# A change to a kernel

A Trainium2 kernel in raw Bass. Each change is traced through the code before it is run; then its result is given, and at the end why.

## The inputs

From the reference program:

~~~python
kernel_name = 'mk_prb_d1_jaxref_r8_150ec5'
_drawn_inputs = setup_inputs
def setup_inputs(seed: int=0):
    np.random.seed(seed)
    _w = jnp.asarray
    def _L0_attn_setup():
        import jax, jax.numpy as jnp
        import numpy as np
        B, S, D, H = (2, 128, 128, 16)
        DK = D // H
        DE = D // 8
        SCALE = 1.0 / float(np.sqrt(DK))
        def _reference_tuple_inner(X, Wq, Wk, Wv, Wo, We):
            b, s, d = X.shape
            h, dk = (H, d // H)
            ctx = X @ We.T
            influence = jnp.einsum('bqe,bke->bqk', ctx, ctx)
            def heads(W):
                return (X @ W.T).reshape(b, s, h, dk).transpose(0, 2, 1, 3)
            Q, K, V = (heads(Wq), heads(Wk), heads(Wv))
            scores = jnp.einsum('bhqd,bhkd->bhqk', Q, K) * SCALE + 0.1 * influence[:, None]
            attn = jax.nn.softmax(scores, axis=-1)
            out = jnp.einsum('bhqk,bhkd->bhqd', attn, V)
            out = out.transpose(0, 2, 1, 3).reshape(b, s, d) @ Wo.T
            return (out, attn)
        key = jax.random.key(seed)
        ks = jax.random.split(key, 6)
        p = lambda k, shape: jax.random.normal(k, shape, dtype=jnp.float32) * 0.02
        return {'X': jax.random.normal(ks[0], (B, S, D), dtype=jnp.float32), 'Wq': p(ks[1], (D, D)), 'Wk': p(ks[2], (D, D)), 'Wv': p(ks[3], (D, D)), 'Wo': p(ks[4], (D, D)), 'We': p(ks[5], (DE, D))}
    _L0_attn_in = _L0_attn_setup()
    def _L0_ffn_setup():
        import jax, jax.numpy as jnp
        import numpy as np
        NUM_EXPERTS = 8
        TOP_K = 2
        key = jax.random.key(seed)
        ks = jax.random.split(key, 6)
        B, S, D, F = (2, 256, 128, 512)
        E = NUM_EXPERTS
        sd = 1.0 / np.sqrt(D)
        sf = 1.0 / np.sqrt(F)
        return {'x': jax.random.normal(ks[0], (B, S, D), dtype=jnp.float32), 'gate_w': jax.random.normal(ks[1], (E, D), dtype=jnp.float32) * sd, 'w1': jax.random.uniform(ks[2], (F, E, D), dtype=jnp.float32, minval=-sd, maxval=sd), 'b1': jax.random.uniform(ks[3], (E, F), dtype=jnp.float32, minval=-sd, maxval=sd), 'w2': jax.random.uniform(ks[4], (D, E, F), dtype=jnp.float32, minval=-sf, maxval=sf), 'b2': jax.random.uniform(ks[5], (E, D), dtype=jnp.float32, minval=-sf, maxval=sf)}
    _L0_ffn_in = _L0_ffn_setup()
    _d = {'L0_attn_X': _L0_attn_in['X'], 'L0_attn_Wq': _L0_attn_in['Wq'], 'L0_attn_Wk': _L0_attn_in['Wk'], 'L0_attn_Wv': _L0_attn_in['Wv'], 'L0_attn_Wo': _L0_attn_in['Wo'], 'L0_attn_We': _L0_attn_in['We'], 'L0_ffn_gate_w': _L0_ffn_in['gate_w'], 'L0_ffn_w1': _L0_ffn_in['w1'], 'L0_ffn_b1': _L0_ffn_in['b1'], 'L0_ffn_w2': _L0_ffn_in['w2'], 'L0_ffn_b2': _L0_ffn_in['b2']}
    _x0 = _d['L0_attn_X']
    _d['L0_attn_X'] = jax.random.normal(jax.random.fold_in(jax.random.key(seed), 1), (32, 256, 128), dtype=_x0.dtype)
    del _x0
    return _d
def setup_inputs(seed=0):
    import zlib
    import numpy as np
    out = dict(_drawn_inputs(seed))
    spreads = {}
    factors = {'L0_attn_Wq': 8.0,
     'L0_attn_Wk': 8.0,
     'L0_attn_Wv': 8.0,
     'L0_attn_Wo': 8.0,
     'L0_attn_We': 8.0,
     'L0_ffn_b1': 6.983,
     'L0_ffn_b2': 4.924}
    for name, (base, spread) in spreads.items():
        noise = np.random.default_rng([zlib.crc32(name.encode()), seed]).standard_normal(out[name].shape)
        drawn = base * np.exp(spread * noise) if base else spread * noise
        out[name] = jnp.asarray(drawn.astype(out[name].dtype))
    for name, factor in factors.items():
        out[name] = (out[name] * factor).astype(out[name].dtype)
    return out
~~~

## The kernel

This version passes the check below. Parts that the changes do not touch are left out, as marked.

~~~python
from contextlib import ExitStack
import concourse.bass as bass
from concourse import mybir
F32 = mybir.dt.float32
F16 = mybir.dt.float16
I32 = mybir.dt.int32
U32 = mybir.dt.uint32
ALU = mybir.AluOpType
ACT = mybir.ActivationFunctionType
AX = mybir.AxisListType
P = 128
D = 128
B = 32
S = 256
H = 16
DK = D // H
DE = D // 8
NE = 8
FF = 512
FC = FF // P
NT = B * S // P
EPS = 1e-5
SLOT = 256
ET = -(-(2 * B * S) // SLOT) + NE
NA = 8
VB = 272
DIGIT = 3
ROWS = 3 * DK + 3 * DE
WCH = 1024
WS = 2.0 ** 8
FS = 2.0 ** 10
SCALE = DK ** -0.5
CTX = (0.1 / SCALE) ** 0.5
RW = 2 * D + 2
LAG = 2
START = 4
HALF = B // 2
NW = 3 * D + 32
CQ, CK, CV, CE, CG = 0, D, 2 * D, 3 * D, 3 * D + DE
TERMS = ((0, 0), (0, 1), (1, 0))
class Step:
    def __init__(self, half, r):
        self.half, self.r = half, r
    def at(self, off):
        n = self.r + off
        return 2 * self.half + n, n % 2, self.half + n // 2
def attention_flags(k, b0):
    first, last = (0, HALF - 1) if b0 == 0 else (b0, B - 1)
    ahead = {"p": 3, "l": 2, "m": 1}
    return {s: first + (ahead.get(s, 0) if b0 else 0) <= k + off <= last + (0 if b0 else ahead.get(s, 0))
            for s, off in (("p", 3), ("l", 2), ("m", 1), ("x", 0), ("o", -1), ("c", -2))}
ALL = dict.fromkeys("plmxoc", True)
def attention_steps(eng, b0, body):
    for k in range(b0 if b0 else -1, b0 + 2):
        body(Step(k // 2, k % 2), attention_flags(k, b0), k)
    with eng.Fori(b0 // 2 + 1, b0 // 2 + HALF // 2 - 2, 1) as half:
        for r in range(2):
            body(Step(half, r), ALL, None)
    for k in range(b0 + HALF - 4, b0 + HALF + 2):
        body(Step(k // 2, k % 2), attention_flags(k, b0), k)
def expert_steps(eng, body, expert_of=None):
    expert_of = expert_of or (lambda t: None)
    e = e_before = None
    for t in range(-1, ET + 1):
        e, e_before = (expert_of(t) if 0 <= t < ET else None), e
        body(t // 4, t % 4, t + 1 < ET, 0 <= t < ET, t >= 1, e, e_before)
def expert_numbers(nc, eng, words, unit):
    word = nc.values_load_multi_w_load_instructions(words[:, :], engines=[eng.engine], min_val=0, max_val=(NE ** 5 - 1) * unit,
                                                    skip_runtime_bounds_check_because="every digit was clamped to the last expert on the chip")[1]
    return lambda t: eng.snap((word[t // 4] >> (DIGIT * (t % 4))) & ((NE - 1) * unit))
def build(nc, X, Wsmall, Wo, W12, B1, B2, out):
    with ExitStack() as ctx:
        def sb(name, shape, dt):
            return ctx.enter_context(nc.sbuf_tensor(name, shape, dt))
        def sem(name):
            return ctx.enter_context(nc.semaphore(name))
        slots_x = nc.dram_tensor("slots_x", [ET * SLOT, RW // 2], F32, kind="Internal").ap()
        slots_y = nc.dram_tensor("slots_y", [ET * SLOT, D], F32, kind="Internal").ap()
        qk_dram = nc.dram_tensor("qk_dram", [2, 3 * DK, H * 2 * S], F16, kind="Internal").ap()
        ctx_dram = nc.dram_tensor("ctx_dram", [2, B // 2, 2 * DE, 6 * S], F16, kind="Internal").ap()
        x = sb("x", [P, NT, D], F32)
        rows = sb("rows", [P, NT, RW], F16)
        xT = sb("xT", [P, 2, B * S], F16)
# ... lines 84 to 86 left out
        ws = sb("ws", [P, 2, NW], F16)
# ... lines 88 to 90 left out
        A = sb("A", [P, NA, 2, S], F32)
        V = sb("V", [P, 2, 4 * VB], F32)
        O = sb("O", [P, 2, 2, S], F32)
# ... lines 94 to 102 left out
        before = sb("before", [P, P], F16)
        ones16 = sb("ones16", [P, P], F16)
        first = sb("first", [P, NE], F16)
        lower = sb("lower", [P, NE, NE], F32)
        gate_hi = sb("gate_hi", [P, 2 * NE], F16)
        cnt16 = sb("cnt16", [NT, NE], F16)
        zeros = sb("zeros", [P, RW // 2], F32)
        mean = sb("mean", [P, NT], F32)
        rstd = sb("rstd", [P, NT], F32)
        shift = sb("shift", [P, NT], F32)
# ... lines 113 to 115 left out
        picked = sb("picked", [P, NT * NE], F16)
        cnt8 = sb("cnt8", [P, 4, NE], F32)
        tile_no = sb("tile_no", [1, ET + 4], I32)
        tile_e = sb("tile_e", [1, 2, ET // 4], I32)
        slot_p = sb("slot_p", [P, 4, 2], F32)
        stats = A[:, 0, :, :].rearrange("p h s -> p (h s)")[:, 0:NT * 6].rearrange("p (t s) -> p t s", s=6)
        part_c = [A[:, NA // 2 + r, :, :].rearrange("p h s -> p (h s)").bitcast(F16).rearrange("p (a t) -> p a t", a=2) for r in range(4)]
        early = w12[:, :, :].rearrange("p a n -> p (a n)")
        taken = [0]
        def temp(n, dt=F32):
            cols = n * (2 if dt == F32 else 1)
            taken[0] += cols
            v = early[:, taken[0] - cols:taken[0]]
            return v.bitcast(F32) if dt == F32 else v
        xn32 = [temp(4 * D).rearrange("p (j d) -> p j d", d=D) for _ in range(4)]
        ws_stage = temp(NW)
        L, Dl, Ex, Ta, Tb, Tc = (temp(NT * NE).rearrange("p (t e) -> p t e", e=NE) for _ in range(6))
        sel0, sel1, score = (temp(NT * NE, F16).rearrange("p (t e) -> p t e", e=NE) for _ in range(3))
        earlier = temp(NT * NE, F16)[0:NT, :].rearrange("p (t e) -> p t e", e=NE)
        best, second, top = (temp(NT) for _ in range(3))
# ... lines 136 to 140 left out
        def carve(n, dt):
            v = free[:, at[0]:at[0] + n * (2 if dt == F32 else 1)]
            at[0] += n * (2 if dt == F32 else 1)
            return v.bitcast(F32) if dt == F32 else v
# ... lines 145 to 153 left out
        MX = [ctx.enter_context(nc.psum_tensor(f"mx{i}", [P, 1024], F32)) for i in range(2)]
        bank = [w[:, 512 * i:512 * i + 512] for w in MX for i in range(2)]
        bank += [ctx.enter_context(nc.psum_tensor(f"bank{i}", [P, 512], F32)) for i in range(4, 8)]
        EX, PV, MISC = bank[4:6], bank[6], bank[7]
        def head_values(par, c, g, i):
            at_ = VB * (2 * c + g % 2) - 16 * (g % 2) + 32 * (4 * (g // 2) + i)
            return V[:, par, at_:at_ + 32]
        s_x = [sem(f"s_x{q}") for q in range(4)]
        s_ws, s_small, s_wst, s_b2 = sem("s_ws"), sem("s_small"), sem("s_wst"), sem("s_b2")
        s_xn, s_whi, s_wlo, s_cntr, s_earlier, s_place = (sem(n) for n in ("s_xn", "s_whi", "s_wlo", "s_cntr", "s_earlier", "s_place"))
        s_pd, s_prob, s_prob1 = sem("s_pd"), sem("s_prob"), sem("s_prob1")
        s_const, s_zero, s_post = sem("s_const"), sem("s_zero"), sem("s_post")
        s_hiw, s_low = sem("s_hiw"), sem("s_low")
        s_d, s_var, s_sd, s_rstd, s_hi, s_rows, s_tr, s_xt, s_gate = (sem(n) for n in ("s_d", "s_var", "s_sd", "s_rstd", "s_hi", "s_rows", "s_tr", "s_xt", "s_gate"))
        s_sub, s_exp8, s_m, s_cnt, s_routed, s_scat = (sem(n) for n in ("s_sub", "s_exp8", "s_m", "s_cnt", "s_routed", "s_scat"))
# ... lines 169 to 180 left out
        s_cw = [sem(f"s_cw{i}") for i in range(4)]
        s_out = sem("s_out")
        block = ctx.enter_context(nc.Block())
        NCONST, NPOST, NPROB, NRANK = 27, 5, 3, 12
        NG = NT // 4
        NCH = 2 * NE * FF // WCH
        def chunk_of(s, k, first_half):
            if not first_half or (k is not None and k not in range(HALF - 4, HALF)):
                return None
            if s.r == 0:
                return s.half - 1
            return NCH - 1 if k == HALF - 1 else None
        @block.sync
        def _(sp):
            sp.dma_start(ws_stage, Wsmall).then_inc(s_ws, 16)
            for q, sm in enumerate(s_x):
                n = slice(q * NT // 4, (q + 1) * NT // 4)
# ... lines 198 to 202 left out
            def context(r):
                sp.wait_ge(s_cl, r + 1)
                for q in range(2):
                    lo, hi = (part_c[r][:, a:a + 1, q * S:(q + 1) * S] for a in range(2))
                    dst = ctx_dram[q, 4 * r:4 * r + 4].rearrange("i c (m t) -> (i c) m t", m=6)
                    sp.dma_start(dst[:, 1:5], hi.to_broadcast([P, 4, S])).then_inc(s_cw[r], 16)
                    sp.dma_start(dst[:, 0:6:5], lo.to_broadcast([P, 2, S])).then_inc(s_cw[r], 16)
            def load(half2, par2, g):
                heads = slice(8 * g, 8 * g + 8)
                c = ctx_dram[par2, half2:half2 + 1, 0:DE] if isinstance(half2, int) else ctx_dram[par2, bass.ds(half2, 1), 0:DE]
                c = c.rearrange("o c (n t) -> (o c n) t", n=3)
                sp.dma_start(stack[3 * DK:ROWS, par2, heads, :, :], c.unsqueeze(1).to_broadcast([3 * DE, 8, 2 * S])).then_inc(s_st[par2][g], 16)
                sp.wait_ge(s_wr[par2], 64 * (half2 + 1))
                sp.dma_start(stack[0:3 * DK, par2, heads, :, :], qk_dram[par2, :, 16 * g * S:16 * (g + 1) * S].rearrange("r (h c) -> r h c", h=8)).then_inc(s_st[par2][g], 16)
            def write(par3, n_hq, n_lq):
                q = qk_dram[par3]
                part = 2 * S * P
                sp.wait_ge(s_hq, n_hq)
                sp.dma_start(bass.AP(q.tensor, q.offset + part, [[2 * S, P], [S, 2], [1, S]]), hi_qk[:, :, :]).then_inc(s_wr[par3], 16)
                sp.dma_start(bass.AP(q.tensor, q.offset, [[2 * S, P], [2 * part + S, 2], [1, S]]), hi_qk[:, :, :]).then_inc(s_wr[par3], 16)
                sp.wait_ge(s_lq, n_lq)
                for side in range(2):
                    sp.dma_start(bass.AP(q.tensor, q.offset + (S if side else 2 * part), [[2 * S, P], [1, S]]), lo_qk[:, side, :]).then_inc(s_wr[par3], 16)
# ... lines 226 to 233 left out
            def shift_rows(a, b1_, par1):
                sp.wait_ge(s_mt, 2 * b1_ + a + 1)
                for c in range(2):
                    sp.dma_start(stack[ROWS:ROWS + 1, par1, 8 * a:8 * a + 8, 0, c * P:(c + 1) * P], mT[8 * c:8 * c + 8, par1, a, :]).then_inc(s_mr[par1][a], 16)
# ... lines 238 to 285 left out
            def store(n, buf):
                sp.wait_ge(s_yp, n + 1)
                dst = ys[n] if isinstance(n, int) else ys[bass.ds(n, 1)].rearrange("n p s d -> (n p) s d")
                sp.dma_start(dst, ye[buf]).then_inc(s_ys[buf], 16)
# ... lines 290 to 308 left out
        def _(pool):
            c = [0]
            def const(ins, wait=False):
                c[0] += 1
                ins.then_inc(s_const, 1)
                if wait:
                    pool.wait_ge(s_const, c[0])
            const(pool.memset(zeros[:, :], 0.0))
            const(pool.memset(ident[:, :], 0.0))
            const(pool.memset(ident16[:, :], 0.0))
            const(pool.memset(before[:, :], 1.0))
            const(pool.memset(ones16[:, :], 1.0), wait=True)
            for m in (ident, ident16):
                const(pool.affine_select(out=m[:, :], in_=m[:, :], compare_op=ALU.not_equal, fill=1.0, base=0,
                                         pattern=[[-1, P]], channel_multiplier=1))
            const(pool.affine_select(out=before[:, :], in_=before[:, :], compare_op=ALU.is_gt, fill=0.0, base=0,
                                     pattern=[[1, P]], channel_multiplier=-1))
            const(pool.iota(tile_no[:, :], pattern=[[1, ET + 4]], base=0, channel_multiplier=0))
            const(pool.memset(gate_hi[:, :], 0.0))
            const(pool.memset(lower[:, :, :], 0.0), wait=True)
            for e in range(NE):
                const(pool.memset(first[:, e:e + 1], float(NE - e)))
            for e in range(1, NE):
                const(pool.memset(lower[:, e, 0:e], 1.0))
            const(pool.memset(cnt8[:, :, :], 0.0), wait=True)
            assert c[0] == NCONST
            for par in range(2):
# ... lines 336 to 340 left out
            for par in range(2):
                ins = pool.memset(V[:, par, :].rearrange("p (n j) -> p n j", n=4)[:, :, 0:256].rearrange("p n (j d) -> p n j d", d=32)[:, :, :, DK:DK + 1], 1.0)
            ins.then_inc(s_post, 1)
            chain = [0]
            def link(ins):
                chain[0] += 1
                ins.then_inc(s_pd, 1)
                pool.wait_ge(s_pd, chain[0])
            def sum_experts(out_, v, into):
                link(pool.tensor_tensor(into[:, :, 0:4], v[:, :, 0:4], v[:, :, 4:8], ALU.add))
                link(pool.tensor_tensor(into[:, :, 0:2], into[:, :, 0:2], into[:, :, 2:4], ALU.add))
                link(pool.tensor_tensor(out_, into[:, :, 0], into[:, :, 1], ALU.add))
            for g in range(NG):
                if g % (NG // 2) == 0:
                    pool.wait_ge(s_rstd, 2 * g // NG + 1)
                if g >= 4:
                    pool.wait_ge(s_rows, g - 3)
                for j in range(4):
                    t = 4 * g + j
                    ins = pool.tensor_scalar(xn32[g % 4][:, j, :], x[:, t, :], mean[:, t:t + 1], rstd[:, t:t + 1], ALU.subtract, ALU.mult)
                ins.then_inc(s_xn, 1)
            pool.wait_ge(s_exp8, 1)
            sum_experts(top, Ex, Ex)
            assert chain[0] == NPROB
            pool.wait_ge(s_cntr, 2)
            tiles, upto, before_, start_ = (cnt8[:, i, :] for i in range(4))
            link(pool.tensor_scalar(tiles, upto, SLOT / 2 - 0.5, 1 / SLOT, ALU.add, ALU.mult))
# ... lines 368 to 375 left out
            def places(j, into):
                link(pool.tensor_tensor(into, Ta, sel[j], ALU.mult))
                sum_experts(tmp[2 + j][:, :], into, into)
                pool.tensor_copy(pos[j][:, :], tmp[2 + j][:, :]).then_inc(s_place, 1)
                pool.wait_ge(s_place, j + 1)
# ... lines 381 to 399 left out
            for sm in s_ys:
                pool.wait_ge(sm, 16 * (ET // 4))
            for n in range(HALF):
                for m in range(8):
# ... lines 404 to 406 left out
                    if 2 * n + j:
                        pool.wait_ge(s_yg[i], 32 * n + 16 * j)
                    pool.indirect_dma_start(x[:, t, :], None, slots_y, bass.IndirectOffsetOnAxis(pos[j][:, t:t + 1], 0), compute_op=ALU.add).then_inc(s_yg[i], 16)
        @block.scalar
        def _(act):
            act.wait_ge(s_ws, 16)
            act.activation(ws[:, 0, :], ws_stage, ACT.Copy, scale=WS).then_inc(s_hiw, 1)
            act.wait_ge(s_const, NCONST)
            act.activation(gate_hi[:, 0:NE], ws_stage[:, CG:CG + NE], ACT.Copy, scale=WS).then_inc(s_hiw, 1)
            act.wait_ge(s_small, 32)
            def root(h):
                half = slice(h * NT // 2, (h + 1) * NT // 2)
                act.wait_ge(s_var, h + 1)
                act.activation(tmp[1][:, half], tmp[0][:, half], ACT.Sqrt).then_inc(s_sd, 1)
            def project_hi(b):
                act.wait_ge(s_qk, b + 1)
                if b:
                    act.wait_ge(s_wr[1 - b % 2], 64)
                act.activation(hi_qk[:, :, :].rearrange("p a t -> p (a t)"), MISC[:, :], ACT.Copy, scale=1 / WS).then_inc(s_hq, 1)
            def context_hi(r):
                act.wait_ge(s_cx, r + 1)
                act.activation(part_c[r][:, 1, :], bank[5][:, :], ACT.Copy, scale=CTX / WS).then_inc(s_ch, 1)
            root(0)
            zero_rows = slots_x.rearrange("(n p) c -> p n c", p=P)
            act.dma_start(zero_rows, zeros[:, :].unsqueeze(1).to_broadcast([P, ET * SLOT // P, RW // 2])).then_inc(s_zero, 16)
            for g in range(NG):
                act.wait_ge(s_tr, g + 1)
                for part in range(2):
                    act.activation(xT[:, part, g * 4 * P:(g + 1) * 4 * P], bank[2 * (g % 2) + part][:, :], ACT.Copy).then_inc(s_xt, 1)
                if g == 1:
                    root(1)
                if g in (3, 7):
                    project_hi(g // 4)
                if g in (6, 10, 14):
                    context_hi((g - 6) // 4)
            context_hi(3)
            act.wait_ge(s_post, NPOST)
            def attend(s, f, k, first_half=True):
                b, par, half = s.at(0)
# ... lines 446 to 449 left out
                for u in range(8):
                    g = u // 2
                    if (u == 1 and f["o"]) or (u == 5 and f["x"]):
                        bb, pp, gg = (bo, paro, 1) if u == 1 else (b, par, 0)
                        act.wait_ge(s_pv, 4 * bb + 2 * gg + 2)
                        if k is None or bb >= 2:
                            act.wait_ge(s_ot, bb - 1)
                        act.activation(O[:, pp, gg, :], PV[:, 0:S], ACT.Copy).then_inc(s_pe, 1)
                    if f["x"]:
                        for n in (2 * u, 2 * u + 1):
                            act.wait_ge(s_ex, 16 * b + n + 1)
                            if k != 0 or g >= 2:
                                act.wait_ge(s_pv, 4 * b + g - 1)
                            if k == 0 and n == NA // 2:
                                for sm in s_cw:
                                    act.wait_ge(sm, 64)
                            act.activation(A[:, n % NA, :, :].rearrange("p h s -> p (h s)"), EX[n % 2][:, :], ACT.Exp, scale=SCALE).then_inc(s_xp, 1)
                    if u == 1 and f["p"]:
                        act.wait_ge(s_qk, b3_ + 1)
                        if k is None or b3_ >= 1:
                            act.wait_ge(s_wr[1 - par3], 64 * (s.at(2)[2] + 1))
                        act.activation(hi_qk[:, :, :].rearrange("p a t -> p (a t)"), MISC[:, :], ACT.Copy, scale=1 / WS).then_inc(s_hq, 1)
                    if k == -1 and u == 5:
                        act.wait_ge(s_sub, 1)
                        act.activation(Ex, Dl, ACT.Exp, scale=1 / WS).then_inc(s_exp8, 1)
                        act.wait_ge(s_sub, 2)
                        act.activation(second, second, ACT.Exp, scale=1 / WS).then_inc(s_exp8, 1)
                    if u == 3 and f["m"]:
                        act.wait_ge(s_v, b1_ + 1)
                        if k is None or b1_ >= 2:
                            act.wait_ge(s_pv, 4 * b1_ - 4)
                        act.activation(V[:, par1, :].rearrange("p (n j) -> p n j", n=4)[:, :, 0:256].rearrange("p n (j d) -> p n j d", d=32)[:, :, :, 0:DK],
                                       MISC[:, 0:S].rearrange("p (n j d) -> p n j d", n=4, d=DK), ACT.Copy, scale=1 / WS).then_inc(s_vc, 1)
                    if u == 6 and ch is not None:
                        act.wait_ge(s_wst, 16 * (ch + 1))
                        dst = w12[:, 0, ch * WCH:(ch + 1) * WCH] if isinstance(ch, int) else w12[:, 0, bass.ds(ch * WCH, WCH)]
                        act.activation(dst, w_stage[:, :], ACT.Copy, scale=FS).then_inc(s_whi, 1)
                    if u == 7 and f["o"]:
                        act.wait_ge(s_oT, bo + 1)
                        if k is None or bo >= 1:
                            act.wait_ge(s_wo, bo)
                        act.activation(oT[:, :], MISC[:, 0:2 * P], ACT.Copy).then_inc(s_oTe, 1)
                if k == 1:
                    act.wait_ge(s_routed, 1)
                    act.wait_ge(s_place, 2)
            attention_steps(act, 0, attend)
            def weigh(n, buf):
                act.wait_ge(s_sp, n + 1)
                act.wait_ge(s_fy, n + 1)
                for h in range(2):
                    ins = act.activation(ye[buf][:, h, :], ye[buf][:, h, :], ACT.Copy, scale=slot_p[:, buf, h:h + 1])
                ins.then_inc(s_yp, 1)
            def expert(quad, r, a, b, c, e, e_before):
                t = 4 * quad + r
# ... lines 504 to 517 left out
        def _(dve):
            chain = [0]
            def link(ins, n=1):
                chain[0] += n
                ins.then_inc(s_d, 1)
                dve.wait_ge(s_d, chain[0])
            def then(ins):
                chain[0] += 1
                ins.then_inc(s_d, 1)
            dve.wait_ge(s_hiw, 1)
            dve.scalar_tensor_tensor(out=ws[:, 1, :], in0=ws_stage, scalar=WS, in1=ws[:, 0, :], op0=ALU.mult, op1=ALU.subtract).then_inc(s_low, 1)
            flat = lambda v: v.rearrange("p t e -> p (t e)")
            def measure(q):
                dve.wait_ge(s_x[q], 16)
                for t in range(q * NT // 4, (q + 1) * NT // 4):
                    ins = dve.bn_stats(stats[:, t, :], x[:, t, :])
                then(ins)
            def spread(h):
                half = slice(h * NT // 2, (h + 1) * NT // 2)
                st = stats[:, half, :]
                t0, t1, t2, t3 = (t[:, half] for t in tmp)
                dve.wait_ge(s_d, chain[0])
                for out_, a, b_, op in ((t1, st[:, :, 1], st[:, :, 4], ALU.add), (t2, st[:, :, 1], st[:, :, 4], ALU.subtract), (t3, st[:, :, 2], st[:, :, 5], ALU.add)):
                    ins = dve.tensor_tensor(out_, a, b_, op)
                link(ins)
                dve.tensor_scalar(mean[:, half], t1, 0.5, None, ALU.mult)
                dve.tensor_tensor(t2, t2, t2, ALU.mult)
                link(dve.tensor_scalar(t3, t3, 1.0 / D, EPS, ALU.mult, ALU.add))
                dve.scalar_tensor_tensor(out=t0, in0=t2, scalar=0.25, in1=t3, op0=ALU.mult, op1=ALU.add).then_inc(s_var, 1)
                dve.wait_ge(s_var, h + 1)
            def scale(h):
                half = slice(h * NT // 2, (h + 1) * NT // 2)
                t0, t1, t2, t3 = (t[:, half] for t in tmp)
                dve.wait_ge(s_sd, h + 1)
                link(dve.reciprocal(t2, t1))
                link(dve.tensor_tensor(t3, t2, t2, ALU.mult))
                link(dve.tensor_tensor(t3, t3, t0, ALU.mult))
                link(dve.tensor_scalar(t3, t3, -0.5, 1.5, ALU.mult, ALU.add))
                dve.tensor_tensor(rstd[:, half], t2, t3, ALU.mult).then_inc(s_rstd, 1)
            def split(g):
                tiles = slice(4 * g, 4 * g + 4)
                dve.wait_ge(s_xn, g + 1)
                dve.tensor_copy(rows[:, tiles, 2:2 + D], xn32[g % 4]).then_inc(s_hi, 1)
                dve.wait_ge(s_hi, g + 1)
                dve.tensor_tensor(rows[:, tiles, 2 + D:RW], xn32[g % 4], rows[:, tiles, 2:2 + D], ALU.subtract).then_inc(s_rows, 1)
            def project_lo(b):
                dve.wait_ge(s_hq, b + 1)
                if b:
                    dve.wait_ge(s_wr[1 - b % 2], 64)
                dve.scalar_tensor_tensor(out=lo_qk[:, :, :].rearrange("p a t -> p (a t)"), in0=MISC[:, :], scalar=1 / WS,
                                         in1=hi_qk[:, :, :].rearrange("p a t -> p (a t)"), op0=ALU.mult, op1=ALU.subtract).then_inc(s_lq, 1)
            def context_lo(r):
                dve.wait_ge(s_ch, r + 1)
                dve.scalar_tensor_tensor(out=part_c[r][:, 0, :], in0=bank[5][:, :], scalar=CTX / WS,
                                         in1=part_c[r][:, 1, :], op0=ALU.mult, op1=ALU.subtract).then_inc(s_cl, 1)
            measure(0)
            measure(1)
            spread(0)
            measure(2)
            scale(0)
            measure(3)
            spread(1)
            split(0)
            split(1)
            scale(1)
            for g in range(2, NG):
                split(g)
                if g in (5, 9):
                    project_lo((g - 5) // 4)
                if g in (8, 12):
                    context_lo((g - 8) // 4)
            context_lo(2)
            context_lo(3)
            each = lambda v: v.unsqueeze(2).to_broadcast([P, NT, NE])
            def route():
                dve.wait_ge(s_gate, NG)
                for h in range(2):
                    logits = bank[(4, 6)[h]][:, :].rearrange("p (t a e) -> p t a e", a=2, e=NE)
                    then(dve.tensor_copy(Tb[:, h * NT // 2:(h + 1) * NT // 2, :], logits[:, :, 1, :]))
                dve.wait_ge(s_d, chain[0])
                for h in range(2):
                    half = slice(h * NT // 2, (h + 1) * NT // 2)
                    logits = bank[(4, 6)[h]][:, :].rearrange("p (t a e) -> p t a e", a=2, e=NE)
                    then(dve.tensor_tensor(L[:, half, :], Tb[:, half, :], logits[:, :, 0, :], ALU.add))
                dve.wait_ge(s_d, chain[0])
                link(dve.tensor_reduce(best, L, AX.X, ALU.max))
                dve.tensor_tensor(Dl, L, each(best), ALU.subtract).then_inc(s_sub, 1)
                dve.wait_ge(s_sub, 1)
                weight = first[:, :].unsqueeze(1).to_broadcast([P, NT, NE])
                link(dve.scalar_tensor_tensor(out=score, in0=Dl, scalar=0.0, in1=weight, op0=ALU.is_equal, op1=ALU.mult))
                link(dve.tensor_reduce(best, score, AX.X, ALU.max))
                link(dve.tensor_tensor(sel0, score, each(best), ALU.is_equal))
                link(dve.scalar_tensor_tensor(out=L, in0=sel0, scalar=-3.0e38, in1=Dl, op0=ALU.mult, op1=ALU.add))
                dve.tensor_reduce(second, L, AX.X, ALU.max).then_inc(s_d, 1)
                chain[0] += 1
                dve.wait_ge(s_d, chain[0])
                dve.tensor_tensor(Tb, L, each(second), ALU.subtract).then_inc(s_sub, 1)
                dve.wait_ge(s_sub, 2)
                link(dve.scalar_tensor_tensor(out=score, in0=Tb, scalar=0.0, in1=weight, op0=ALU.is_equal, op1=ALU.mult))
                link(dve.tensor_reduce(best, score, AX.X, ALU.max))
                link(dve.tensor_tensor(sel1, score, each(best), ALU.is_equal))
                dve.tensor_tensor(picked[:, :], flat(sel0), flat(sel1), ALU.add).then_inc(s_m, 1)
            def prefix():
                dve.wait_ge(s_cnt, 1)
                counts = MISC[0:NT, 0:NE]
                dve.tensor_copy(cnt16[:, :], counts).then_inc(s_earlier, 1)
                dve.tensor_tensor(earlier, before[0:NT, 0:NT].unsqueeze(2).to_broadcast([NT, NT, NE]), counts.unsqueeze(1).to_broadcast([NT, NT, NE]), ALU.mult).then_inc(s_earlier, 1)
            def counted():
                dve.wait_ge(s_cnt, 2)
                dve.tensor_copy(flat(Ta), MISC[:, :]).then_inc(s_cntr, 1)
                dve.tensor_copy(cnt8[:, 1, :], PV[:, S:S + NE]).then_inc(s_cntr, 1)
            def probs():
                dve.wait_ge(s_pd, NPROB)
                dve.wait_ge(s_exp8, 2)
                link(dve.reciprocal(tmp[1][:, :], top))
                then(dve.tensor_tensor(prob[:, :], second, tmp[1][:, :], ALU.mult))
                dve.tensor_copy(rows_p, tmp[1][:, :]).then_inc(s_prob, 1)
            def table():
# ... lines 636 to 651 left out
                link(dve.tensor_scalar(tile_e[:, 0, :], word, float(FF), None, ALU.mult))
                dve.tensor_scalar(tile_e[:, 1, :], word, float(FC), None, ALU.mult).then_inc(s_routed, 1)
            pieces = table()
            c_rd = 0
            def attend(s, f, k, first_half=True):
                b, par, half = s.at(0)
                b1_, par1, half1 = s.at(1)
                ch = chunk_of(s, k, first_half)
                for u in range(8):
                    if k == -1 and u == 3:
                        route()
                    if k == -1 and u == 6:
                        prefix()
                    if k == 0 and u == 0:
# ... lines 666 to 741 left out
        def _(pe):
            pe.wait_ge(s_const, NCONST)
            pe.wait_ge(s_low, 1)
            def xcols(part, b, n=S, o=0):
                return xT[:, part, b * S + o:b * S + o + n] if isinstance(b, int) else xT[:, part, bass.ds(b * S + o, n)]
            def project(b):
                for side, col in ((0, CQ), (1, CK)):
                    for n, (pa, pb) in enumerate(TERMS):
                        mm = pe.matmul(MISC[:, side * S:(side + 1) * S], ws[:, pa, col:col + D], xcols(pb, b), start=(n == 0), stop=(n == 2))
                mm.then_inc(s_qk, 1)
            def context(r):
                if r:
                    pe.wait_ge(s_cl, r)
                for q in range(2):
                    for n, (pa, pb) in enumerate(TERMS):
                        for i in range(4):
                            mm = pe.matmul(bank[5][32 * i:32 * i + 32, q * S:(q + 1) * S], ws[:, pa, CE:CE + 32], xcols(pb, 8 * r + 2 * i + q), start=(n == 0), stop=(n == 2))
                mm.then_inc(s_cx, 1)
            pe.wait_ge(s_hiw, 2)
            for g in range(NG + 2):
                if g < NG:
                    pe.wait_ge(s_rows, g + 1)
                    if g >= 2:
                        pe.wait_ge(s_xt, 2 * g - 2)
                    for part in range(2):
                        for j in range(4):
                            mm = pe.matmul(bank[2 * (g % 2) + part][:, j * P:(j + 1) * P], rows[:, 4 * g + j, 2 + part * D:2 + (part + 1) * D], ident16[:, :], start=True, stop=True)
                    mm.then_inc(s_tr, 1)
                if g >= 2:
                    pe.wait_ge(s_xt, 2 * g - 2)
                    for t in range(4 * g - 8, 4 * g - 4):
                        out_ = bank[4 if t < NT // 2 else 6][:, t % (NT // 2) * 2 * NE:(t % (NT // 2) + 1) * 2 * NE]
                        pe.matmul(out_, xT[:, 0, t * P:(t + 1) * P], ws[:, :, CG:CG + NE], start=True, stop=False)
                        mm = pe.matmul(out_, xT[:, 1, t * P:(t + 1) * P], gate_hi[:, :], start=False, stop=True)
                    mm.then_inc(s_gate, 1)
                if g in (2, 6):
                    if g == 6:
# ... lines 779 to 783 left out
                def readers(u, off, f):
                    n = lambda o: s.at(off + o)[0]
                    return {0: f["c"] and (s_acc, n(-2) + 1), 1: f["p"] and (s_lq, n(3) + 1), 3: f["m"] and (s_vc, n(1) + 1),
                            5: f["o"] and (s_on, n(-1) + 1), 7: f["o"] and (s_oTe, n(-1) + 1)}[u]
# ... lines 788 to 805 left out
            def attend(s, f, k):
# ... lines 807 to 824 left out
                for u in range(8):
# ... lines 826 to 867 left out
                    if u == 3 and f["m"]:
                        drained(3, s, f, k)
                        for q in range(2):
                            for n, (pa, pb) in enumerate(TERMS):
                                mm = pe.matmul(MISC[:, q * P:(q + 1) * P], xcols(pa, b1_, P, q * P), ws[:, pb, CV:CV + D], start=(n == 0), stop=(n == 2))
                        mm.then_inc(s_v, 1)
                    if k == -1 and u == 5:
                        pe.wait_ge(s_vc, 1)
                        pe.wait_ge(s_m, 1)
                        for e in range(NE):
                            mm = pe.matmul(MISC[0:NT, e:e + 1], picked[:, :].rearrange("p (t e) -> p t e", e=NE)[:, :, e], ones16[:, 0:1], start=True, stop=True)
                        mm.then_inc(s_cnt, 1)
                    if k == -1 and u == 7:
                        pe.wait_ge(s_earlier, 2)
                        pe.matmul(PV[:, S:S + NE], ones16[0:NT, :], cnt16[:, :], start=True, stop=True)
                        pe.matmul(MISC[:, :], ones16[0:NT, :], earlier.rearrange("p t e -> p (t e)"), start=True, stop=False)
                        pe.matmul(MISC[:, :], before[:, :], picked[:, :], start=False, stop=True).then_inc(s_cnt, 1)
                    if u == 5 and f["o"]:
                        drained(5, s, f, k)
# ... lines 887 to 936 left out
def kernel(L0_attn_X, L0_attn_Wq, L0_attn_Wk, L0_attn_Wv, L0_attn_Wo, L0_attn_We, L0_ffn_gate_w, L0_ffn_w1, L0_ffn_b1, L0_ffn_w2, L0_ffn_b2):
# ... lines 938 to 955 left out
    ins = [nc.dram_tensor(n, list(a.shape), mybir.dt.from_np(a.dtype), kind="ExternalInput").ap() for n, a in arrays.items()]
    out = nc.dram_tensor("out_rows", [B * S, D], F32, kind="ExternalOutput").ap()
# ... lines 958 to 961 left out
~~~

## The check

Each version is built for the chip and then run in the instruction-level simulator with its race detector on. The run must end, and the outputs must be finite and agree with the reference within bounds. A version can fail by a data race, a semaphore race, a deadlock, NaN or inf, wrong values, a read of memory that it has not written, or a refusal by the build. The simulator fills memory that was never written with NaN and refuses most reads of bytes that still belong to an earlier tile.

## Change 1, to the kernel above

~~~diff
--- before.py
+++ after.py
@@ -33,6 +33,8 @@
 CTX = (0.1 / SCALE) ** 0.5
 RW = 2 * D + 2
 LAG = 2
+ZROWS = 9
+RANGES = ((0, 16), (16, 32), (32, 64))
 START = 4
 HALF = B // 2
 NW = 3 * D + 32
@@ -104,9 +106,8 @@
         ones16 = sb("ones16", [P, P], F16)
         first = sb("first", [P, NE], F16)
         lower = sb("lower", [P, NE, NE], F32)
-        gate_hi = sb("gate_hi", [P, 2 * NE], F16)
         cnt16 = sb("cnt16", [NT, NE], F16)
-        zeros = sb("zeros", [P, RW // 2], F32)
+        probe = sb("probe", [1, 1], F32)
         mean = sb("mean", [P, NT], F32)
         rstd = sb("rstd", [P, NT], F32)
         shift = sb("shift", [P, NT], F32)
@@ -119,6 +120,7 @@
         tile_e = sb("tile_e", [1, 2, ET // 4], I32)
         slot_p = sb("slot_p", [P, 4, 2], F32)
         stats = A[:, 0, :, :].rearrange("p h s -> p (h s)")[:, 0:NT * 6].rearrange("p (t s) -> p t s", s=6)
+        zeros = A[:, 1:NA // 2, :, :].rearrange("p n h s -> p (n h s)")[:, 0:ZROWS * RW // 2]
         part_c = [A[:, NA // 2 + r, :, :].rearrange("p h s -> p (h s)").bitcast(F16).rearrange("p (a t) -> p a t", a=2) for r in range(4)]
         early = w12[:, :, :].rearrange("p a n -> p (a n)")
         taken = [0]
@@ -160,7 +162,7 @@
             return V[:, par, at_:at_ + 32]
         s_x = [sem(f"s_x{q}") for q in range(4)]
         s_ws, s_small, s_wst, s_b2 = sem("s_ws"), sem("s_small"), sem("s_wst"), sem("s_b2")
-        s_xn, s_whi, s_wlo, s_cntr, s_earlier, s_place = (sem(n) for n in ("s_xn", "s_whi", "s_wlo", "s_cntr", "s_earlier", "s_place"))
+        s_xn, s_xa, s_whi, s_wlo, s_cntr, s_earlier, s_place = (sem(n) for n in ("s_xn", "s_xa", "s_whi", "s_wlo", "s_cntr", "s_earlier", "s_place"))
         s_pd, s_prob, s_prob1 = sem("s_pd"), sem("s_prob"), sem("s_prob1")
         s_const, s_zero, s_post = sem("s_const"), sem("s_zero"), sem("s_post")
         s_hiw, s_low = sem("s_hiw"), sem("s_low")
@@ -181,7 +183,7 @@
         s_cw = [sem(f"s_cw{i}") for i in range(4)]
         s_out = sem("s_out")
         block = ctx.enter_context(nc.Block())
-        NCONST, NPOST, NPROB, NRANK = 27, 5, 3, 12
+        NCONST, NPOST, NPROB, NRANK = 26, 5, 3, 12
         NG = NT // 4
         NCH = 2 * NE * FF // WCH
         def chunk_of(s, k, first_half):
@@ -313,7 +315,6 @@
                 ins.then_inc(s_const, 1)
                 if wait:
                     pool.wait_ge(s_const, c[0])
-            const(pool.memset(zeros[:, :], 0.0))
             const(pool.memset(ident[:, :], 0.0))
             const(pool.memset(ident16[:, :], 0.0))
             const(pool.memset(before[:, :], 1.0))
@@ -324,7 +325,7 @@
             const(pool.affine_select(out=before[:, :], in_=before[:, :], compare_op=ALU.is_gt, fill=0.0, base=0,
                                      pattern=[[1, P]], channel_multiplier=-1))
             const(pool.iota(tile_no[:, :], pattern=[[1, ET + 4]], base=0, channel_multiplier=0))
-            const(pool.memset(gate_hi[:, :], 0.0))
+            const(pool.memset(zeros, 0.0))
             const(pool.memset(lower[:, :, :], 0.0), wait=True)
             for e in range(NE):
                 const(pool.memset(first[:, e:e + 1], float(NE - e)))
@@ -351,11 +352,12 @@
                 link(pool.tensor_tensor(into[:, :, 0:2], into[:, :, 0:2], into[:, :, 2:4], ALU.add))
                 link(pool.tensor_tensor(out_, into[:, :, 0], into[:, :, 1], ALU.add))
             for g in range(NG):
-                if g % (NG // 2) == 0:
-                    pool.wait_ge(s_rstd, 2 * g // NG + 1)
+                for i, (t0, t1) in enumerate(RANGES):
+                    if 4 * g == t0:
+                        pool.wait_ge(s_rstd, i + 1)
                 if g >= 4:
                     pool.wait_ge(s_rows, g - 3)
-                for j in range(4):
+                for j in range(2):
                     t = 4 * g + j
                     ins = pool.tensor_scalar(xn32[g % 4][:, j, :], x[:, t, :], mean[:, t:t + 1], rstd[:, t:t + 1], ALU.subtract, ALU.mult)
                 ins.then_inc(s_xn, 1)
@@ -409,13 +411,13 @@
                     pool.indirect_dma_start(x[:, t, :], None, slots_y, bass.IndirectOffsetOnAxis(pos[j][:, t:t + 1], 0), compute_op=ALU.add).then_inc(s_yg[i], 16)
         @block.scalar
         def _(act):
+            act.wait_ge(s_const, 5)
+            act.activation(probe[:, :], ones16[0:1, 0:1], ACT.Sqrt)
             act.wait_ge(s_ws, 16)
             act.activation(ws[:, 0, :], ws_stage, ACT.Copy, scale=WS).then_inc(s_hiw, 1)
             act.wait_ge(s_const, NCONST)
-            act.activation(gate_hi[:, 0:NE], ws_stage[:, CG:CG + NE], ACT.Copy, scale=WS).then_inc(s_hiw, 1)
-            act.wait_ge(s_small, 32)
             def root(h):
-                half = slice(h * NT // 2, (h + 1) * NT // 2)
+                half = slice(*RANGES[h])
                 act.wait_ge(s_var, h + 1)
                 act.activation(tmp[1][:, half], tmp[0][:, half], ACT.Sqrt).then_inc(s_sd, 1)
             def project_hi(b):
@@ -426,15 +428,30 @@
             def context_hi(r):
                 act.wait_ge(s_cx, r + 1)
                 act.activation(part_c[r][:, 1, :], bank[5][:, :], ACT.Copy, scale=CTX / WS).then_inc(s_ch, 1)
+            def normalise(g):
+                for i, (t0, t1) in enumerate(RANGES):
+                    if 4 * g == t0:
+                        act.wait_ge(s_rstd, i + 1)
+                if g >= 4:
+                    act.wait_ge(s_rows, g - 3)
+                for j in (2, 3):
+                    t = 4 * g + j
+                    ins = act.activation(xn32[g % 4][:, j, :], x[:, t, :], ACT.Identity, bias=shift[:, t:t + 1], scale=rstd[:, t:t + 1])
+                ins.then_inc(s_xa, 1)
             root(0)
-            zero_rows = slots_x.rearrange("(n p) c -> p n c", p=P)
-            act.dma_start(zero_rows, zeros[:, :].unsqueeze(1).to_broadcast([P, ET * SLOT // P, RW // 2])).then_inc(s_zero, 16)
+            zero_rows = slots_x.rearrange("(p n r) c -> p n (r c)", p=P, r=ZROWS)
+            act.dma_start(zero_rows, zeros.unsqueeze(1).to_broadcast([P, ET * SLOT // (P * ZROWS), ZROWS * RW // 2])).then_inc(s_zero, 16)
+            for g in range(3):
+                normalise(g)
+            root(1)
             for g in range(NG):
+                if g + 3 < NG:
+                    normalise(g + 3)
                 act.wait_ge(s_tr, g + 1)
                 for part in range(2):
                     act.activation(xT[:, part, g * 4 * P:(g + 1) * 4 * P], bank[2 * (g % 2) + part][:, :], ACT.Copy).then_inc(s_xt, 1)
-                if g == 1:
-                    root(1)
+                if g == 3:
+                    root(2)
                 if g in (3, 7):
                     project_hi(g // 4)
                 if g in (6, 10, 14):
@@ -458,6 +475,8 @@
                     if f["x"]:
                         for n in (2 * u, 2 * u + 1):
                             act.wait_ge(s_ex, 16 * b + n + 1)
+                            if k == 0 and n == 0:
+                                act.wait_ge(s_zero, 16)
                             if k != 0 or g >= 2:
                                 act.wait_ge(s_pv, 4 * b + g - 1)
                             if k == 0 and n == NA // 2:
@@ -470,9 +489,9 @@
                             act.wait_ge(s_wr[1 - par3], 64 * (s.at(2)[2] + 1))
                         act.activation(hi_qk[:, :, :].rearrange("p a t -> p (a t)"), MISC[:, :], ACT.Copy, scale=1 / WS).then_inc(s_hq, 1)
                     if k == -1 and u == 5:
-                        act.wait_ge(s_sub, 1)
+                        act.wait_ge(s_sub, 3)
                         act.activation(Ex, Dl, ACT.Exp, scale=1 / WS).then_inc(s_exp8, 1)
-                        act.wait_ge(s_sub, 2)
+                        act.wait_ge(s_sub, 4)
                         act.activation(second, second, ACT.Exp, scale=1 / WS).then_inc(s_exp8, 1)
                     if u == 3 and f["m"]:
                         act.wait_ge(s_v, b1_ + 1)
@@ -493,6 +512,7 @@
                     act.wait_ge(s_routed, 1)
                     act.wait_ge(s_place, 2)
             attention_steps(act, 0, attend)
+            act.wait_ge(s_small, 32)
             def weigh(n, buf):
                 act.wait_ge(s_sp, n + 1)
                 act.wait_ge(s_fy, n + 1)
@@ -533,7 +553,7 @@
                     ins = dve.bn_stats(stats[:, t, :], x[:, t, :])
                 then(ins)
             def spread(h):
-                half = slice(h * NT // 2, (h + 1) * NT // 2)
+                half = slice(*RANGES[h])
                 st = stats[:, half, :]
                 t0, t1, t2, t3 = (t[:, half] for t in tmp)
                 dve.wait_ge(s_d, chain[0])
@@ -546,17 +566,19 @@
                 dve.scalar_tensor_tensor(out=t0, in0=t2, scalar=0.25, in1=t3, op0=ALU.mult, op1=ALU.add).then_inc(s_var, 1)
                 dve.wait_ge(s_var, h + 1)
             def scale(h):
-                half = slice(h * NT // 2, (h + 1) * NT // 2)
+                half = slice(*RANGES[h])
                 t0, t1, t2, t3 = (t[:, half] for t in tmp)
                 dve.wait_ge(s_sd, h + 1)
                 link(dve.reciprocal(t2, t1))
                 link(dve.tensor_tensor(t3, t2, t2, ALU.mult))
                 link(dve.tensor_tensor(t3, t3, t0, ALU.mult))
                 link(dve.tensor_scalar(t3, t3, -0.5, 1.5, ALU.mult, ALU.add))
-                dve.tensor_tensor(rstd[:, half], t2, t3, ALU.mult).then_inc(s_rstd, 1)
+                link(dve.tensor_tensor(rstd[:, half], t2, t3, ALU.mult))
+                dve.scalar_tensor_tensor(out=shift[:, half], in0=mean[:, half], scalar=-1.0, in1=rstd[:, half], op0=ALU.mult, op1=ALU.mult).then_inc(s_rstd, 1)
             def split(g):
                 tiles = slice(4 * g, 4 * g + 4)
                 dve.wait_ge(s_xn, g + 1)
+                dve.wait_ge(s_xa, g + 1)
                 dve.tensor_copy(rows[:, tiles, 2:2 + D], xn32[g % 4]).then_inc(s_hi, 1)
                 dve.wait_ge(s_hi, g + 1)
                 dve.tensor_tensor(rows[:, tiles, 2 + D:RW], xn32[g % 4], rows[:, tiles, 2:2 + D], ALU.subtract).then_inc(s_rows, 1)
@@ -570,53 +592,53 @@
                 dve.wait_ge(s_ch, r + 1)
                 dve.scalar_tensor_tensor(out=part_c[r][:, 0, :], in0=bank[5][:, :], scalar=CTX / WS,
                                          in1=part_c[r][:, 1, :], op0=ALU.mult, op1=ALU.subtract).then_inc(s_cl, 1)
+            each = lambda v, half: v[:, half].unsqueeze(2).to_broadcast([P, v[:, half].shape[1], NE])
+            def route(h):
+                half = slice(h * NT // 2, (h + 1) * NT // 2)
+                n = NT // 2
+                dve.wait_ge(s_gate, NG // 2 * (h + 1))
+                logits = bank[(4, 6)[h]][:, 0:n * NE].rearrange("p (t e) -> p t e", e=NE)
+                L_, Dl_, Tb_, score_, sel0_, sel1_ = (v[:, half, :] for v in (L, Dl, Tb, score, sel0, sel1))
+                link(dve.tensor_reduce(best[:, half], logits, AX.X, ALU.max))
+                dve.tensor_tensor(Dl_, logits, each(best, half), ALU.subtract).then_inc(s_sub, 1)
+                dve.wait_ge(s_sub, 2 * h + 1)
+                weight = first[:, :].unsqueeze(1).to_broadcast([P, n, NE])
+                link(dve.scalar_tensor_tensor(out=score_, in0=Dl_, scalar=0.0, in1=weight, op0=ALU.is_equal, op1=ALU.mult))
+                link(dve.tensor_reduce(best[:, half], score_, AX.X, ALU.max))
+                link(dve.tensor_tensor(sel0_, score_, each(best, half), ALU.is_equal))
+                link(dve.scalar_tensor_tensor(out=L_, in0=sel0_, scalar=-3.0e38, in1=Dl_, op0=ALU.mult, op1=ALU.add))
+                link(dve.tensor_reduce(second[:, half], L_, AX.X, ALU.max))
+                dve.tensor_tensor(Tb_, L_, each(second, half), ALU.subtract).then_inc(s_sub, 1)
+                dve.wait_ge(s_sub, 2 * h + 2)
+                link(dve.scalar_tensor_tensor(out=score_, in0=Tb_, scalar=0.0, in1=weight, op0=ALU.is_equal, op1=ALU.mult))
+                link(dve.tensor_reduce(best[:, half], score_, AX.X, ALU.max))
+                link(dve.tensor_tensor(sel1_, score_, each(best, half), ALU.is_equal))
+                dve.tensor_tensor(picked[:, :].rearrange("p (t e) -> p t e", e=NE)[:, half, :], sel0_, sel1_, ALU.add).then_inc(s_m, 1)
             measure(0)
+            spread(0)
+            scale(0)
             measure(1)
-            spread(0)
-            measure(2)
-            scale(0)
-            measure(3)
             spread(1)
             split(0)
+            scale(1)
             split(1)
-            scale(1)
-            for g in range(2, NG):
+            measure(2)
+            split(2)
+            split(3)
+            measure(3)
+            spread(2)
+            scale(2)
+            for g in range(4, NG):
                 split(g)
                 if g in (5, 9):
                     project_lo((g - 5) // 4)
                 if g in (8, 12):
                     context_lo((g - 8) // 4)
+                if g == 11:
+                    route(0)
             context_lo(2)
+            route(1)
             context_lo(3)
-            each = lambda v: v.unsqueeze(2).to_broadcast([P, NT, NE])
-            def route():
-                dve.wait_ge(s_gate, NG)
-                for h in range(2):
-                    logits = bank[(4, 6)[h]][:, :].rearrange("p (t a e) -> p t a e", a=2, e=NE)
-                    then(dve.tensor_copy(Tb[:, h * NT // 2:(h + 1) * NT // 2, :], logits[:, :, 1, :]))
-                dve.wait_ge(s_d, chain[0])
-                for h in range(2):
-                    half = slice(h * NT // 2, (h + 1) * NT // 2)
-                    logits = bank[(4, 6)[h]][:, :].rearrange("p (t a e) -> p t a e", a=2, e=NE)
-                    then(dve.tensor_tensor(L[:, half, :], Tb[:, half, :], logits[:, :, 0, :], ALU.add))
-                dve.wait_ge(s_d, chain[0])
-                link(dve.tensor_reduce(best, L, AX.X, ALU.max))
-                dve.tensor_tensor(Dl, L, each(best), ALU.subtract).then_inc(s_sub, 1)
-                dve.wait_ge(s_sub, 1)
-                weight = first[:, :].unsqueeze(1).to_broadcast([P, NT, NE])
-                link(dve.scalar_tensor_tensor(out=score, in0=Dl, scalar=0.0, in1=weight, op0=ALU.is_equal, op1=ALU.mult))
-                link(dve.tensor_reduce(best, score, AX.X, ALU.max))
-                link(dve.tensor_tensor(sel0, score, each(best), ALU.is_equal))
-                link(dve.scalar_tensor_tensor(out=L, in0=sel0, scalar=-3.0e38, in1=Dl, op0=ALU.mult, op1=ALU.add))
-                dve.tensor_reduce(second, L, AX.X, ALU.max).then_inc(s_d, 1)
-                chain[0] += 1
-                dve.wait_ge(s_d, chain[0])
-                dve.tensor_tensor(Tb, L, each(second), ALU.subtract).then_inc(s_sub, 1)
-                dve.wait_ge(s_sub, 2)
-                link(dve.scalar_tensor_tensor(out=score, in0=Tb, scalar=0.0, in1=weight, op0=ALU.is_equal, op1=ALU.mult))
-                link(dve.tensor_reduce(best, score, AX.X, ALU.max))
-                link(dve.tensor_tensor(sel1, score, each(best), ALU.is_equal))
-                dve.tensor_tensor(picked[:, :], flat(sel0), flat(sel1), ALU.add).then_inc(s_m, 1)
             def prefix():
                 dve.wait_ge(s_cnt, 1)
                 counts = MISC[0:NT, 0:NE]
@@ -658,8 +680,6 @@
                 b1_, par1, half1 = s.at(1)
                 ch = chunk_of(s, k, first_half)
                 for u in range(8):
-                    if k == -1 and u == 3:
-                        route()
                     if k == -1 and u == 6:
                         prefix()
                     if k == 0 and u == 0:
@@ -757,7 +777,7 @@
                         for i in range(4):
                             mm = pe.matmul(bank[5][32 * i:32 * i + 32, q * S:(q + 1) * S], ws[:, pa, CE:CE + 32], xcols(pb, 8 * r + 2 * i + q), start=(n == 0), stop=(n == 2))
                 mm.then_inc(s_cx, 1)
-            pe.wait_ge(s_hiw, 2)
+            pe.wait_ge(s_hiw, 1)
             for g in range(NG + 2):
                 if g < NG:
                     pe.wait_ge(s_rows, g + 1)
@@ -770,9 +790,8 @@
                 if g >= 2:
                     pe.wait_ge(s_xt, 2 * g - 2)
                     for t in range(4 * g - 8, 4 * g - 4):
-                        out_ = bank[4 if t < NT // 2 else 6][:, t % (NT // 2) * 2 * NE:(t % (NT // 2) + 1) * 2 * NE]
-                        pe.matmul(out_, xT[:, 0, t * P:(t + 1) * P], ws[:, :, CG:CG + NE], start=True, stop=False)
-                        mm = pe.matmul(out_, xT[:, 1, t * P:(t + 1) * P], gate_hi[:, :], start=False, stop=True)
+                        for n, (pa, pb) in enumerate(((0, 0), (0, 1), (1, 0))):
+                            mm = pe.matmul(bank[4 if t < NT // 2 else 6][:, t % (NT // 2) * NE:(t % (NT // 2) + 1) * NE], xT[:, pa, t * P:(t + 1) * P], ws[:, pb, CG:CG + NE], start=(n == 0), stop=(n == 2))
                     mm.then_inc(s_gate, 1)
                 if g in (2, 6):
                     if g == 6:
@@ -873,7 +892,7 @@
                         mm.then_inc(s_v, 1)
                     if k == -1 and u == 5:
                         pe.wait_ge(s_vc, 1)
-                        pe.wait_ge(s_m, 1)
+                        pe.wait_ge(s_m, 2)
                         for e in range(NE):
                             mm = pe.matmul(MISC[0:NT, e:e + 1], picked[:, :].rearrange("p (t e) -> p t e", e=NE)[:, :, e], ones16[:, 0:1], start=True, stop=True)
                         mm.then_inc(s_cnt, 1)
~~~

### Trace

1. The diff in order.
 - Constants: `ZROWS = 9` and `RANGES`, three tile ranges.
 - SBUF: `gate_hi` and the `zeros` tensor go, and `probe` [1,1] comes. `zeros` becomes a view of `A[:, 1:NA // 2]`.
 - Semaphores: `s_xa` is new, and `NCONST` goes from 27 to 26.
 - Pool: the two memsets change, the `s_rstd` waits follow `RANGES`, and tiles j = 0, 1 only are normalised.
 - Scalar engine: a Sqrt probe, `gate_hi` write and early `s_small` wait removed, `normalise`, a third `root`, a new zero DMA shape, an `s_zero` wait before the first Exp into `A`, `s_sub` targets 3 and 4, and `s_small` after the first attention.
 - Vector engine: `shift`, the `s_xa` wait, `route(h)` in halves on banks 4 and 6, and a new prelude order.
 - PE: `s_hiw` 1, three gate matmuls per tile into 8 columns, and `s_m` 2.

2. Does the constant count hold? Memsets of ident, ident16, before and ones16 make 4. Three selects give 7, iota 8, zeros 9, lower 10, eight `first` 18, seven `lower` 25, cnt8 26. The assert holds. The probe's wait for 5 needs the first select, which Pool issues only after `wait_ge(s_const, 4)`, so `ones16` is written by then.

3. Does the `zeros` view fit? `A[:, 1:4]` holds 3·2·256 = 1536 floats, and 9·258/2 = 1161 are taken. `stats` uses 64·6 = 384 of `A[:, 0]`'s 512, and `part_c` uses slots 4 to 7, so all three are disjoint. ET = 64 + 8 = 72, giving 18432 rows = 128·16·9. Source and destination are both [128, 16, 1161], and every row of `slots_x` is covered. The DMA is issued after `act.wait_ge(s_const, NCONST)`, so the memset has landed.

4. Can Exp overwrite the zeros while the DMA still reads them? The first write to A in attention is at k = 0, n = 0. The scalar engine now waits `s_zero` 16 there, and slots 1 to 3 come later on the same engine. For a DMA, the Trainium skill's page "DMA: Bandwidth & Descriptors" says that only the full 16 shows that everything landed. This closes on that wait.

5. Statistics by range. `measure(0)` covers tiles 0 to 15 and `spread(0)` takes exactly those. `spread(1)` takes 16 to 31 after `measure(1)`, and `spread(2)` takes 32 to 63 after both `measure(2)` and `measure(3)`. Each `spread` starts with `dve.wait_ge(s_d, chain[0])`, which includes the `then` increments. The `tmp` slices of different ranges are disjoint.

6. Is `shift` safe? `rstd` is now linked before the `scalar_tensor_tensor` reads it, as the page "VectorE: DVE Perf Modes" requires: its DRAIN does not make a same-engine read-after-write safe. `mean` was written many waits earlier. `s_rstd` rises on `shift`, so its readers have `mean`, `rstd` and `shift`. The value is x·rstd − mean·rstd, the same quantity as Pool's (x − mean)·rstd.

7. The `xn32` ring. Pool writes j = 0, 1 and the scalar engine j = 2, 3 of `xn32[g % 4]`, which are disjoint bytes. Both wait `s_rows` ≥ g − 3 from g = 4, so `split(g − 4)` is complete. `split` waits `s_xn` and `s_xa` at g + 1. The trip g = 0 needs no row wait, g = 7 waits 4, and g = 15 waits 12. Range starts 0, 16, 32 fall at g = 0, 4, 8 with `s_rstd` 1, 2, 3.

8. Can the new prelude hang?
 - Scalar engine: root(0), normalise 0 to 2, root(1). root(1) needs `spread(1)`, which Vector reaches after scale(0). scale(0) needs only root(0).
 - Vector then does split(0), and scale(1) needs root(1), which comes after three normalises that need only `s_rstd` 1. No cycle.
 - Loop g = 0: normalise(3), then `s_tr` 1 from split(0). g = 1: normalise(4) wants `s_rstd` 2 and `s_rows` 1. g = 2: normalise(5) wants `s_rows` 2. g = 3: normalise(6) wants `s_rows` 3, and `s_tr` 4 needs split(3).
 - split(3) needs normalise(3), done at g = 0. Vector then runs spread(2), the scalar engine reaches root(2) at g = 3, and scale(2) follows. normalise(8) at g = 5 wants `s_rstd` 3, by then available. split(4) to split(6) need normalises 4 to 6, which are issued before root(2).
 - Last: g = 12 issues normalise(15), waiting `s_rows` 12.

9. `route(0)` after `split(11)`. It waits `s_gate` 8, which PE gives at g = 9 once tiles 0 to 31 are done. PE's g = 9 needs `s_rows` 10 and `s_xt` 16, both behind Vector's position. Does anyone write bank 4 while Vector reads it? Gate matmuls from g = 10 go to bank 6, transposes use banks 0 to 3, context bank 5 and project bank 7. No collision there.

10. `route(1)` between `context_lo(2)` and `context_lo(3)`. It waits `s_gate` 16, given at PE's g = 17. A context(3) in front of that would wait `s_cl` 3, which `context_lo(2)` already raised. The lines placing the contexts are left out, but no printed wait closes a loop. PE's reuse of PV at k = −1 follows `s_m` 2, so both routes have then read their banks. Earlier accesses in `attend` are left out; route's reads have moved earlier, not later.

11. Gate arithmetic. The terms are x_hi·w_hi, x_hi·w_lo and x_lo·w_hi, the same three as before, now summed in PSUM. Columns reach 32·8 = 256, inside one bank. Each tile's group is finished before the next `start=True`, so clearing a bank's bits harms no open sum. `s_hiw` now rises once and PE waits 1; `s_low` covers the low half.

12. Routing in halves. `best`, `second`, `L`, `Dl`, `score` and `sel` are sliced by half, and every dependent pair is linked or waited through `s_sub` 2h + 1 and 2h + 2. The scalar engine's Exp waits 3 for all of `Dl`, and 4 before overwriting `second`, after its last reader `Tb_`. `picked` is complete at `s_m` 2, the new PE target. Each Vector instruction takes at most one tensor from PSUM.

13. Who depended on the early `s_small` wait? No printed scalar-engine instruction before the experts names a small buffer, and the wait returns before `weigh` and `expert`. The lines that issue those DMAs are left out. If another engine drew its ordering only from this wait, for example a first-attention read of `wo`, it would now race. PE's `attend` is partly left out and cannot settle that. Nothing printed shows such a reader.

14. Leftover names. `flat` and `then` are still defined and used. `each` has a new signature and its printed uses match; `table` is partly left out. Space falls slightly.

15. Forecast: the printed lines show no fault. The riskiest new access is the zero DMA reading slots that Exp later writes, closed by `act.wait_ge(s_zero, 16)`. The remaining doubt is the moved `s_small` wait, which would show as a data race.

Verdict before the run: it passes the check (chance of passing: 77 in 100).

### Result

The version passed the check. It also gave the right result on a Trainium2 chip.

## Why change 1 passed

A near version failed with a data race:

~~~text
PsumBankConflict: PSUM bank conflict (core 0): DVE READ(bank4) and the earlier PE WRITE(bank4) both use PSUM bank 4, partitions 0-31, and nothing orders them: the earlier instruction is PE instruction #256 and engine DVE is only synchronized with PE instructions through #212.
Prior Instruction I-10047 :  PE Matmult out=[dt.float32@bank4_set+280:[[512, 128], [1, 8]]] in=[dt.float16@ws_set+400:[[832, 128], [1, 8]], dt.float16@xT_set+12672:[[16384, 128], [1, 128]]] start_tensor_calc=False stop_tensor_calc=True tile_size=(128, 128) tile_position=(0, 0)  update:S[s_gate]++1
[cut]
~~~

From that version to this one:

~~~diff
--- before.py
+++ after.py
@@ -598,5 +598,5 @@
                 n = NT // 2
                 dve.wait_ge(s_gate, NG // 2 * (h + 1))
-                logits = bank[4][:, :].rearrange("p (t e) -> p t e", e=NE)[:, half, :]
+                logits = bank[(4, 6)[h]][:, 0:n * NE].rearrange("p (t e) -> p t e", e=NE)
                 L_, Dl_, Tb_, score_, sel0_, sel1_ = (v[:, half, :] for v in (L, Dl, Tb, score, sel0, sel1))
                 link(dve.tensor_reduce(best[:, half], logits, AX.X, ALU.max))
@@ -792,5 +792,5 @@
                     for t in range(4 * g - 8, 4 * g - 4):
                         for n, (pa, pb) in enumerate(((0, 0), (0, 1), (1, 0))):
-                            mm = pe.matmul(bank[4][:, t * NE:(t + 1) * NE], xT[:, pa, t * P:(t + 1) * P], ws[:, pb, CG:CG + NE], start=(n == 0), stop=(n == 2))
+                            mm = pe.matmul(bank[4 if t < NT // 2 else 6][:, t % (NT // 2) * NE:(t % (NT // 2) + 1) * NE], xT[:, pa, t * P:(t + 1) * P], ws[:, pb, CG:CG + NE], start=(n == 0), stop=(n == 2))
                     mm.then_inc(s_gate, 1)
                 if g in (2, 6):
~~~

The easiest place to break was the first routing half. `route(0)` waits `s_gate` for `NG // 2 * (h + 1)` = 8, so tiles 0 to 31 are done, but PE goes on with tiles 32 to 63 while Vector reads. The new version keeps them apart by bank: `bank[4 if t < NT // 2 else 6]` on PE and `bank[(4, 6)[h]]` on Vector.

The near version put all 64 tiles in `bank[4]` (64·8 = 512 columns). Its message shows the result: the PE write at column 280 is tile 35 (35·8), and the xT offset 12672 = 8192 + 35·128 agrees. That is the last matmul of trip g = 10, which raises `s_gate` to 9, one more than `route(0)` waits for. Columns 280 to 287 lie outside the half being read, so no address overlaps, but the bank does.

The rule comes from the message and from the PSUM page of the Trainium skill: two engines must not touch one bank and 32-partition quadrant at once, whatever the columns. The replaced `route()` could use both banks because it waited for all `NG` groups. `route(1)` also waits for all 16. This version ran right on the chip; the near version's chip run is not shown.

The trace in hindsight. The forecast was right. Step 9 decided it: it asked whether anyone writes bank 4 while Vector reads it, and closed on "Gate matmuls from g = 10 go to bank 6", exactly what separates this version from the near one. Its counts hold: g = 9 finishes tiles 28 to 31, and `s_gate` is then 8. Steps 10 and 13 rested partly on left-out lines (the PE trips with the contexts, the readers of the small buffers). The pass, in the simulator and on the chip, leaves no failure from the moved `s_small` wait or from `route(1)` sitting before `context_lo(3)`. Step 15 named the zero DMA as the riskiest access; the near version shows that the bank split was at least as fragile.

To carry over. When a reader of PSUM is moved ahead of the end of the producing loop, list the writes the loop still issues after the awaited count and check that they wait for that reader or go to another bank (or quadrant), not merely to other columns.
